# A change to a kernel

A Trainium2 kernel in raw Bass. Each change is traced through the code before it is run; then its result is given, and at the end why.

## The inputs

From the reference program:

~~~python
kernel_name = 'mk_xattn_ffn_d1_seqx_r2_6e91ce'
~~~

The reference program's inputs, by name, type and shape:

~~~text
x: float32 [8, 512, 1024]
ctx_2048: float32 [8, 512, 1024]
L0_xattn_time_decay: float32 [1024]
L0_xattn_time_first: float32 [1024]
L0_ffn_w_up: float32 [2048, 1024]
L0_ffn_w_down: float32 [1024, 2048]
~~~

## The kernel

This version passes the check below. Parts that the changes do not touch are left out, as marked.

~~~python
from contextlib import ExitStack
import numpy as np
import concourse.bass as bass
from concourse import mybir
F32 = mybir.dt.float32
BF16 = mybir.dt.bfloat16
ALU = mybir.AluOpType
ACT = mybir.ActivationFunctionType
AX_X = mybir.AxisListType.X
P = 128
EPS = 1e-5
QMAX = 127.0
LN_EXP_SET = 6
MAGIC = 1.5 * 2.0**23
def ffn_wkv_program(nc, x, ctx, time_decay, time_first, w_up, w_down, h128, h16i8, h8i16, ident, out):
    B, T, C = x.shape
    F = w_up.shape[0]
    TT = T // P
    CC = C // P
    FC = F // P
    LX = P // CC
    LH = P // FC
    MX = P // LX
    MH = P // LH
    HALF = C // 2
# ... lines 26 to 28 left out
    with es:
        def sb(name, shape, dt=F32):
            return es.enter_context(nc.sbuf_tensor(name, shape, dt))
        def sem(name):
            return es.enter_context(nc.semaphore(name))
        bank = [es.enter_context(nc.psum_tensor(f"bank{i}", [P, 512], F32)) for i in range(6)]
        bank67 = es.enter_context(nc.psum_tensor("bank67", [P, 1024], F32))
        bank += [bank67[:, 0:512], bank67[:, 512:1024]]
        wupT = sb("wupT", [P, MX, F], BF16)
        wdnT = sb("wdnT", [P, MH, C], BF16)
        arena = sb("arena", [P, 24576])
        kb = arena[:, 0:4096].rearrange("p (t c) -> p t c", t=TT)
        x2row = arena[:, 4096:8192].rearrange("p (t c) -> p t c", t=TT)
        resid = arena[:, 8192:12288].rearrange("p (t c) -> p t c", t=TT)
        dealt_x = arena[:, 12288:16384].rearrange("p (m t) -> p m t", m=MX)
        dealt_h = arena[:, 16384:24576].rearrange("p (m t) -> p m t", m=MH)
        qxT = sb("qxT", [P, MX, T], BF16)
        xr = sb("xr", [P, 2, TT, P])
        vr = sb("vr", [P, 2, TT, P])
# ... lines 48 to 57 left out
        hbuf = sb("hbuf", [P, 4 * T])
        hr = hbuf[:, :].rearrange("p (s t) -> p s t", s=4)
        q2T = hbuf[:, :].bitcast(BF16).rearrange("p (s m t) -> p s m t", s=2, m=MH)
        zh = sb("zh", [P, 3, T])
        junk = zx
# ... lines 63 to 73 left out
        (lnv, r0, vpe, nra, rstd, nmr, axm, sqx, lnx, stdx, mxx, invx, sx, rx, vx, nrx, beta, e2,
         m2, inv2, s2, gam, amx2, alpha) = (sm[:, i, :] for i in range(24))
        a2p = sb("a2p", [P, G2])
        wsum = sb("wsum", [P, 2, 16])
        wsc = sb("wsc", [P, 2, 4])
        names = (
            "dve_passed pool_passed const_in ch_in negs_ready ch_step w_in w_abs w_tot w_scale w_cmp w_tern w_turn w_out idb_done "
            "kx_in bn_done k_stats k_ln k_nr k_done "
            "kT_done vT_done ek_ready ev_done scan_done nd_done ln_done rec_ready y0_done y_done yrow_done "
            "x2_done x2Tp_done x2T_ready zxp_done zx_ready copied "
            "up_done relu_ready sq_done lowh_done zh_ready "
            "g2_done amax2 s2_ready step2 gam_ready q2_ready q2Tp_done q2T_ready down_done out_done stored "
            "gx_done sumsq_done lnx_done std_ready stepx sx_ready qx_ready qxTp_done qxT_ready rx_ready beta_step"
        ).split()
# ... lines 88 to 92 left out
        PER_H = [(FC - i + 2) // 3 for i in range(3)]
        hbm = {"x": x.rearrange("b (t p) c -> b p t c", p=P), "ctx": ctx.rearrange("b (t p) c -> b p t c", p=P),
               "out": out.rearrange("b (t p) c -> b p t c", p=P)}
        block = es.enter_context(nc.Block())
        def tern_tile(w, i):
            width = (C, F)[w]
            base = arena[:, 16384 + 1024 * (i % 2):16384 + 1024 * (i % 2) + width // 2]
            return base.bitcast(BF16)
        def cmp_tile(w, i):
            width = (C, F)[w]
            return arena[:, 18432 + 1024 * (i % 2):18432 + 1024 * (i % 2) + width // 2].bitcast(BF16)
        def iterations(eng, body):
            body(-1, True, False)
            with eng.Fori(0, B - 1) as b:
                body(b, True, True)
            body(B - 1, False, True)
        @block.sync
        def _(sp):
            for t, src in ((H128, h128), (H16I8, h16i8), (H8I16, h8i16), (idf, ident)):
                sp.dma_start(t[:, :], src).then_inc(s["const_in"], 16)
            with nc.allow_non_contiguous_dma("1024 channel constants, once"):
# ... lines 114 to 124 left out
            def load_rows(n):
                sp.dma_start(kb, hbm["x"][n]).then_inc(s["kx_in"], 16)
            def load_v(n, c):
                sp.dma_start(vr[:, c % 2], hbm["ctx"][n][:, :, c * P:(c + 1) * P]).then_inc(v_in[c % 2], 16)
            def load_x(n, c):
                sp.dma_start(xr[:, c % 2], hbm["x"][n][:, :, c * P:(c + 1) * P]).then_inc(x_in[c % 2], 16)
            def deal_x(f, c):
                sp.wait_ge(s["zx_ready"], CC * f + c + 1)
                sp.dma_start(dealt_x[c * LX:(c + 1) * LX],
                             zx[:, c % 2, :]).then_inc(dealx[c % 2], 16)
            def deal_h(b, j):
                sp.wait_ge(s["zh_ready"], FC * b + j + 1)
                sp.dma_start(dealt_h[j * LH:(j + 1) * LH],
                             zh[:, j % 3, :]).then_inc(dealh[j % 3], 16)
            load_rows(0)
            for c in range(2):
                load_v(0, c)
                load_x(0, c)
            def body(b, has_front, has_back):
                f = b + 1
                for c in range(CC):
                    if has_front and c + 2 < CC:
                        sp.wait_ge(s["vT_done"], CC * f + c + 1)
                        load_v(f, c + 2)
                    if has_back and c >= 1:
                        deal_h(b, 2 * c - 2)
                    if has_front and 1 <= c < CC - 1:
                        sp.wait_ge(s["x2_done"], CC * f + c)
                        load_x(f, c + 1)
                    if has_back and c >= 1:
                        deal_h(b, 2 * c - 1)
                    if has_front and c >= 2:
                        deal_x(f, c - 2)
                if has_front:
                    sp.wait_ge(s["kT_done"], CC * f + CC)
                    nxt = (b + 2) % B
                    load_rows(nxt)
                    sp.wait_ge(s["vT_done"], CC * f + CC)
                    load_v(nxt, 0)
                    load_v(nxt, 1)
                if has_back:
                    deal_h(b, FC - 2)
                    deal_h(b, FC - 1)
                if has_front:
                    deal_x(f, CC - 2)
                    deal_x(f, CC - 1)
                    sp.wait_ge(s["x2_done"], CC * f + CC)
                    load_x(nxt, 0)
                    load_x(nxt, 1)
                for t in range(TT):
                    if has_back:
                        sp.wait_ge(s["out_done"], 2 * TT * b + 2 * t + 2)
                        sp.dma_start(hbm["out"][b][:, t, :], resid[:, t, :]).then_inc(s["stored"], 16)
                    if has_front:
                        if has_back:
                            sp.wait_ge(s["stored"], 16 * (TT * b + t + 1))
                        sp.dma_start(resid[:, t, :], x2row[:, t, :]).then_inc(s["copied"], 16)
            iterations(sp, body)
            sp.wait_ge(s["stored"], 16 * TT * B)
# ... lines 184 to 188 left out
        def _(pe):
            ones = x2T[:, 0, 0:P]
            for w in range(2):
                n = (FC, CC)[w]
                pe.wait_ge(s["w_abs"], (16, 24)[w] + 1)
                pe.matmul(bank[w][:, 0:16], ones, wsum[:, w, :], start=True, stop=True).then_inc(s["w_tot"], 1)
                if w == 0:
                    pe.wait_ge(s["idb_done"], 1)
                for i in range(n):
                    pe.wait_ge(s["w_tern"], 16 * w + i + 1)
                    groups = (MX, MH)[w] // 8
                    for g in range(groups):
                        t = (i * groups + g)
# ... lines 202 to 205 left out
                        row = tern_tile(w, i)
                        view = row.rearrange("p (h l m) -> p m h l", h=(CC, FC)[w], m=(MX, MH)[w])
                        for m in range(8):
                            mm = pe.transpose(dst[:, m * P:(m + 1) * P], view[:, 8 * g + m], idb[:, :])
                        mm.then_inc(s["w_turn"], 1)
            def turn_kv(f, c):
                kbank, vbank = (2, 3) if c == 0 else (4, 5)
                if c == 0:
                    pe.wait_ge(s["k_done"], TT * f + TT)
                else:
                    pe.wait_ge(s["ek_ready"], CC * f + c)
                if c == 1:
                    pe.wait_ge(s["ev_done"], CC * f + 1)
                pe.wait_ge(v_in[c % 2], 16 * (CC // 2 * f + c // 2 + 1))
                for t in range(TT):
                    mm = pe.transpose(bank[kbank][:, t * P:(t + 1) * P], kb[:, t, c * P:(c + 1) * P], idf[:, :])
                mm.then_inc(s["kT_done"], 1)
                if c >= 1:
                    pe.wait_ge(s["ev_done"], CC * f + c)
                for t in range(TT):
                    mm = pe.transpose(bank[vbank][:, t * P:(t + 1) * P], vr[:, c % 2, t, :], idf[:, :])
                mm.then_inc(s["vT_done"], 1)
            def turn_y(f, c):
                pe.wait_ge(s["y_done"], CC * f + c + 1)
                if 2 <= c < CC - 1:
                    pe.wait_ge(s["zx_ready"], CC * f + c - 1)
                elif c == CC - 1:
                    pe.wait_ge(s["zx_ready"], CC * f + c - 1)
                for t in range(TT):
                    mm = pe.transpose(bank[6][:, t * P:(t + 1) * P], yT[:, t * P:(t + 1) * P], idf[:, :])
                mm.then_inc(s["yrow_done"], 1)
            def turn_x2(f, c):
                pe.wait_ge(s["x2_done"], CC * f + c + 1)
                if c >= 1:
                    pe.wait_ge(s["x2T_ready"], CC * f + c)
                for t in range(TT):
                    mm = pe.transpose(bank[7][:, t * P:(t + 1) * P], x2row[:, t, c * P:(c + 1) * P], idf[:, :])
                mm.then_inc(s["x2Tp_done"], 1)
            def low_x(f, c):
                where = 6 if c < CC - 2 else 4 + (c - (CC - 2))
                pe.wait_ge(s["x2T_ready"], CC * f + c + 1)
                pe.matmul(bank[where][:, :], H128[:, :], x2T[:, c % 2, :], start=True, stop=True)\
                    .then_inc(s["zxp_done"], 1)
            def up(b, j):
                if j == 0:
                    pe.wait_ge(s["qxT_ready"], 2 * TT * b + 2 * TT)
                if j >= 2:
                    pe.wait_ge(s["relu_ready"], FC * b + j - 1)
                for m in range(MX):
                    mm = pe.matmul(bank[j % 2][:, :], wupT[:, m, j * P:(j + 1) * P], qxT[:, m, :],
                                   start=(m == 0), stop=(m == MX - 1))
                mm.then_inc(s["up_done"], 1)
            def low_h(b, j):
                pe.wait_ge(s["sq_done"], FC * b + j + 1)
                if j >= 2:
                    pe.wait_ge(s["zh_ready"], FC * b + j - 1)
                pe.matmul(bank[2 + j % 2][:, :], H128[:, :], hr[:, j % 4, :], start=True, stop=True)\
                    .then_inc(s["lowh_done"], 1)
            def high_h(b, t):
                if t == 0:
                    for i in range(3):
                        pe.wait_ge(dealh[i], 16 * PER_H[i] * b + 16 * PER_H[i])
                for g in range(G2):
                    if t >= 1:
                        pe.wait_ge(s["q2_ready"], G2 * TT * b + G2 * (t - 1) + g + 1)
                    for m in range(4):
                        mm = pe.matmul(bank[g][:, m * P:(m + 1) * P],
                                       dealt_h[:, 4 * g + m, t * P:(t + 1) * P], H16I8[:, :],
                                       start=True, stop=True)
                    mm.then_inc(s["g2_done"], 1)
            def high_x(f, t):
                if t == 0:
                    for i in range(2):
                        pe.wait_ge(dealx[i], 8 * CC * f + 8 * CC)
                else:
                    pe.wait_ge(s["qx_ready"], 2 * TT * f + 2 * t)
                for m in range(MX):
                    mm = pe.matmul(bank67[:, m * P:(m + 1) * P], dealt_x[:, m, t * P:(t + 1) * P],
                                   H8I16[:, :], start=True, stop=True)
                mm.then_inc(s["gx_done"], 1)
            def turn_qx(f, b, t, h, has_back):
                pe.wait_ge(s["qx_ready"], 2 * TT * f + 2 * t + h + 1)
                if h == 0 and has_back:
                    pe.wait_ge(s["q2T_ready"], G2 * TT * b + G2 * t + G2)
                if h == 1 or t >= 1:
                    pe.wait_ge(s["qxT_ready"], 2 * TT * f + 2 * t + h)
                for m in range(4):
                    mm = pe.transpose(bank[5][:, m * P:(m + 1) * P], qx[:, h, m * P:(m + 1) * P], idf[:, :])
                mm.then_inc(s["qxTp_done"], 1)
            def turn_q2(b, f, t, g, has_front):
                pe.wait_ge(s["q2_ready"], G2 * TT * b + G2 * t + g + 1)
                if g >= 1 or t >= 1:
                    pe.wait_ge(s["q2T_ready"], G2 * TT * b + G2 * t + g)
                if g == 0 and t >= 1 and has_front:
                    pe.wait_ge(s["qxT_ready"], 2 * TT * f + 2 * t)
                for m in range(4):
                    mm = pe.transpose(bank[5][:, m * P:(m + 1) * P], q2[:, g, m * P:(m + 1) * P], idf[:, :])
                mm.then_inc(s["q2Tp_done"], 1)
            def down(b, t, h, m0, m1):
                if m0 == 0:
                    if h == 0:
                        pe.wait_ge(s["q2T_ready"], G2 * TT * b + G2 * t + G2)
                    if t >= 1 or h >= 1:
                        pe.wait_ge(s["out_done"], 2 * TT * b + 2 * t + h)
                for m in range(m0, m1):
                    mm = pe.matmul(bank[4][:, :], q2T[:, t % 2, m, :], wdnT[:, m, h * HALF:(h + 1) * HALF],
                                   start=(m == 0), stop=(m == MH - 1), skip_group_check=True)
                if m1 == MH:
                    mm.then_inc(s["down_done"], 1)
            pe.wait_ge(s["w_out"], 32)
            def body(b, has_front, has_back):
                f = b + 1
                if has_front:
                    turn_kv(f, 0)
                for c in range(CC):
                    if has_back:
                        up(b, 2 * c)
                    if has_front and c + 1 < CC:
                        turn_kv(f, c + 1)
                    if has_front and c >= 1:
                        turn_y(f, c - 1)
                    if has_back and c >= 1:
                        low_h(b, 2 * c - 2)
                    if has_back:
                        up(b, 2 * c + 1)
                    if has_front and c >= 1:
                        turn_x2(f, c - 1)
                    if has_back and c >= 1:
                        low_h(b, 2 * c - 1)
                    if has_front and c >= 2:
                        low_x(f, c - 2)
                if has_back:
                    low_h(b, FC - 2)
                if has_front:
                    turn_y(f, CC - 1)
                if has_back:
                    low_h(b, FC - 1)
                if has_front:
                    low_x(f, CC - 2)
                    turn_x2(f, CC - 1)
                    low_x(f, CC - 1)
                for t in range(TT):
                    if has_back:
                        high_h(b, t)
                    if has_front and t >= 1:
                        turn_qx(f, b, t - 1, 0, has_back)
                    if has_back and t >= 1:
                        down(b, t - 1, 0, 0, MH)
                    if has_front and t >= 1:
                        turn_qx(f, b, t - 1, 1, has_back)
                    if has_front:
                        high_x(f, t)
                    for g in range(G2):
                        if has_back:
                            turn_q2(b, f, t, g, has_front)
                            if t >= 1:
                                down(b, t - 1, 1, 4 * g, 4 * g + 4)
                if has_front:
                    turn_qx(f, b, TT - 1, 0, has_back)
                    turn_qx(f, b, TT - 1, 1, has_back)
                if has_back:
                    down(b, TT - 1, 0, 0, MH)
                    down(b, TT - 1, 1, 0, MH)
            iterations(pe, body)
        @block.scalar
        def _(act):
            act.add_instruction(mybir.InstLoadActFuncSet(name=nc.get_next_instruction_name(),
                                                         engine=mybir.EngineType.Activation,
                                                         act_func_set_id=LN_EXP_SET))
            for w in range(2):
                width = (C, F)[w]
                n = (FC, CC)[w]
                act.wait_ge(s["w_in"], (128, 192)[w])
                for i in range(1, n, 2):
                    scrap = front[:, (i // 2) * width // 2:(i // 2 + 1) * width // 2].bitcast(BF16)
                    act.activation(scrap, arena[:, i * width:(i + 1) * width], ACT.Abs,
                                   accum_out=wsum[:, w, i:i + 1]).then_inc(s["w_abs"], 1)
                groups = (MX, MH)[w] // 8
                for i in range(n):
                    for g in range(groups):
                        total = 16 * w + i * groups + g
                        act.wait_ge(s["w_turn"], total + 1)
                        src = bank[2 + total % 2][:, :].bitcast(BF16).rearrange("p (m l) -> p m l", m=8)
                        dst = (wupT, wdnT)[w][:, 8 * g:8 * g + 8, i * P:(i + 1) * P]
                        act.activation(dst, src, ACT.Copy).then_inc(s["w_out"], 1)
            act.wait_ge(s["ch_in"], 32)
# ... lines 392 to 398 left out
            def ln_rows(n):
                act.wait_ge(s["k_stats"], n + 1)
                act.activation(lnv, vpe, ACT.Ln).then_inc(s["k_ln"], 1)
                act.wait_ge(s["k_ln"], 2 * n + 1)
                act.activation(r0, lnv, ACT.Exp, scale=-0.5).then_inc(s["k_ln"], 1)
            def exp_k(f, c):
                act.wait_ge(s["kT_done"], CC * f + c + 1)
                if c >= 2:
                    act.wait_ge(s["nd_done"], CC * f + c - 1)
                act.activation(e[:, c % 2, 1, :], bank[2 if c == 0 else 4][:, :], ACT.Exp,
                               bias=negs[:, c:c + 1]).then_inc(s["ek_ready"], 1)
            def recip(f, c):
                act.wait_ge(s["nd_done"], CC * f + c + 1)
                if c >= 1:
                    act.wait_ge(s["y0_done"], CC * f + c)
                act.activation(rec, nd[:, 1, :], ACT.Ln, scale=esneg[:, c:c + 1]).then_inc(s["ln_done"], 1)
                act.wait_ge(s["ln_done"], CC * f + c + 1)
                act.activation(rec, rec, ACT.Exp, scale=-1.0, bias=negs[:, c:c + 1]).then_inc(s["rec_ready"], 1)
            def x2T_out(f, c):
                act.wait_ge(s["x2Tp_done"], CC * f + c + 1)
                if c >= 2:
                    act.wait_ge(s["zxp_done"], CC * f + c - 1)
                act.activation(x2T[:, c % 2, :], bank[7][:, :], ACT.Copy).then_inc(s["x2T_ready"], 1)
            def zx_out(f, c):
                act.wait_ge(s["zxp_done"], CC * f + c + 1)
                if c >= 2:
                    act.wait_ge(dealx[c % 2], 8 * CC * f + 16 * (c // 2))
                where = 6 if c < CC - 2 else 4 + (c - (CC - 2))
                act.activation(zx[:, c % 2, :], bank[where][:, :], ACT.Copy).then_inc(s["zx_ready"], 1)
            def relu(b, j):
                act.wait_ge(s["up_done"], FC * b + j + 1)
                if j >= 4:
                    act.wait_ge(s["lowh_done"], FC * b + j - 3)
                act.activation(hr[:, j % 4, :], bank[j % 2][:, :], ACT.Relu).then_inc(s["relu_ready"], 1)
            def zh_out(b, j):
                act.wait_ge(s["lowh_done"], FC * b + j + 1)
                if j >= 3:
                    act.wait_ge(dealh[j % 3], 16 * PER_H[j % 3] * b + 16 * (j // 3))
                act.activation(zh[:, j % 3, :], bank[2 + j % 2][:, :], ACT.Copy).then_inc(s["zh_ready"], 1)
            def quant_h(b, t):
                act.wait_ge(s["s2_ready"], TT * b + t + 1)
                for g in range(G2):
                    act.activation(q2[:, g, :], bank[g][:, :], ACT.Copy, scale=s2[:, t:t + 1], bias=MAGIC)\
                        .then_inc(s["q2_ready"], 1)
            def q2T_out(b, t, g):
                act.wait_ge(s["q2Tp_done"], G2 * TT * b + G2 * t + g + 1)
                if t >= 2 and g == 0:
                    act.wait_ge(s["down_done"], 2 * TT * b + 2 * (t - 1))
                act.activation(q2T[:, t % 2, 4 * g:4 * g + 4, :],
                               bank[5][:, :].rearrange("p (m t) -> p m t", m=4), ACT.Copy, bias=-MAGIC)\
                    .then_inc(s["q2T_ready"], 1)
            def sumsq_x(f, t):
                act.wait_ge(s["stepx"], 3 * (TT * f + t) + 1)
                act.activation(junk.rearrange("p a t -> p (a t)")[:, 1:C], bank67[:, 1:C], ACT.Square,
                               accum_out=sqx[:, t:t + 1]).then_inc(s["sumsq_done"], 1)
                act.wait_ge(s["sumsq_done"], TT * f + t + 1)
                act.activation(lnx[:, t:t + 1], sqx[:, t:t + 1], ACT.Ln, scale=1.0 / C**2, bias=EPS)\
                    .then_inc(s["lnx_done"], 1)
                act.wait_ge(s["lnx_done"], TT * f + t + 1)
                act.activation(stdx[:, t:t + 1], lnx[:, t:t + 1], ACT.Exp, scale=0.5).then_inc(s["std_ready"], 1)
            def quant_x(f, t):
                act.wait_ge(s["sx_ready"], TT * f + t + 1)
                act.activation(qx[:, 0, 0:1], bank[6][:, 0:1], ACT.Copy, scale=0.0, bias=MAGIC)
                act.activation(qx[:, 0, 1:512], bank[6][:, 1:512], ACT.Copy, scale=sx[:, t:t + 1], bias=MAGIC)\
                    .then_inc(s["qx_ready"], 1)
                act.activation(qx[:, 1, :], bank[7][:, :], ACT.Copy, scale=sx[:, t:t + 1], bias=MAGIC)\
                    .then_inc(s["qx_ready"], 1)
            ln_rows(0)
            def body(b, has_front, has_back):
                f = b + 1
                if has_front:
                    exp_k(f, 0)
                for c in range(CC):
                    if has_back:
                        relu(b, 2 * c)
                    if has_front and c + 1 < CC:
                        exp_k(f, c + 1)
                    if has_back and c >= 1:
                        zh_out(b, 2 * c - 2)
                    if has_back:
                        relu(b, 2 * c + 1)
                    if has_front:
                        recip(f, c)
                    if has_front and c >= 1:
                        x2T_out(f, c - 1)
                    if has_back and c >= 1:
                        zh_out(b, 2 * c - 1)
                    if has_front and c >= 2:
                        zx_out(f, c - 2)
                if has_back:
                    zh_out(b, FC - 2)
                    zh_out(b, FC - 1)
                if has_front:
                    zx_out(f, CC - 2)
                    x2T_out(f, CC - 1)
                    zx_out(f, CC - 1)
                    for i in range(2):
                        act.wait_ge(dealx[i], 8 * CC * f + 8 * CC)
                for t in range(TT):
                    if has_back:
                        quant_h(b, t)
                    if has_front:
                        sumsq_x(f, t)
                    if has_back:
                        q2T_out(b, t, 0)
                        q2T_out(b, t, 1)
                    if has_front:
                        quant_x(f, t)
                    if has_back:
                        q2T_out(b, t, 2)
                        q2T_out(b, t, 3)
                    if has_front and t == 1:
                        ln_rows(b + 2)
                if has_front:
                    act.activation(rx, lnx, ACT.Exp, scale=-0.5).then_inc(s["rx_ready"], 1)
            iterations(act, body)
        @block.vector
        def _(dve):
            dve.memset(x2T[:, 0, 0:P], 1.0).then_inc(s["w_abs"], 1)
            dve.memset(wsum[:, 1, CC:16], 0.0)
            dve.wait_ge(s["const_in"], 64)
# ... lines 520 to 524 left out
            for w in range(2):
                width = (C, F)[w]
                n = (FC, CC)[w]
                dve.wait_ge(s["w_in"], (128, 192)[w])
                for i in range(0, n, 2):
                    dve.tensor_reduce(wsum[:, w, i:i + 1], arena[:, i * width:(i + 1) * width], AX_X, ALU.add,
                                      apply_absolute_value=True).then_inc(s["w_abs"], 1)
                dve.wait_ge(s["w_tot"], w + 1)
                scale, half, nhalf, per = (wsc[:, w, k:k + 1] for k in range(4))
                k = 4 * w
                dve.tensor_reduce(scale, bank[w][:, 0:16], AX_X, ALU.add).then_inc(s["w_scale"], 1)
                dve.wait_ge(s["w_scale"], k + 1)
                dve.tensor_scalar(scale, scale, 1.0 / (C * F), EPS, ALU.mult, ALU.max).then_inc(s["w_scale"], 1)
                dve.wait_ge(s["w_scale"], k + 2)
                dve.tensor_scalar(half, scale, 0.5, None, ALU.mult)
                dve.tensor_scalar(nhalf, scale, -0.5, None, ALU.mult).then_inc(s["w_scale"], 1)
                dve.tensor_scalar(per, scale, 1.0 / (QMAX * (32.0, 1.0)[w]), None, ALU.mult)\
                    .then_inc(s["w_scale"], 1)
                dve.wait_ge(s["w_scale"], k + 4)
                for i in range(n):
# ... lines 545 to 550 left out
                    dve.wait_ge(s["w_cmp"], 16 * w + i + 1)
                    dve.scalar_tensor_tensor(out=tern_tile(w, i), in0=tile, scalar=half, in1=cmp_tile(w, i),
                                             op0=ALU.is_gt, op1=ALU.subtract).then_inc(s["w_tern"], 1)
            wdn_per = wsc[:, 1, 3:4]
            wup_per = wsc[:, 0, 3:4]
            def row_stats(n, lo, hi):
                if lo == 0:
                    dve.wait_ge(s["kx_in"], 16 * n + 16)
                for t in range(lo, hi):
                    for h in range(2):
                        dve.bn_stats(stats[:, t, h, :], kb[:, t, h * 512:(h + 1) * 512]).then_inc(s["bn_done"], 1)
                dve.wait_ge(s["bn_done"], 3 * TT * n + 3 * lo + 2 * (hi - lo))
                dve.sem_inc(s["dve_passed"], 1)
                for t in range(lo, hi):
                    dve.bn_aggr(mv[:, t, :], stats[:, t, :, :].rearrange("p h s -> p (h s)")).then_inc(s["bn_done"], 1)
            def row_var(n):
                dve.wait_ge(s["bn_done"], 3 * TT * n + 3 * TT)
                dve.tensor_scalar(vpe, mv[:, :, 1], EPS, None, ALU.add).then_inc(s["k_stats"], 1)
            def newton(r, v, tmp, dst, chain, base):
                dve.tensor_tensor(tmp, r, r, ALU.mult).then_inc(chain, 1)
                dve.wait_ge(chain, base + 1)
                dve.tensor_tensor(tmp, tmp, v, ALU.mult).then_inc(chain, 1)
                dve.wait_ge(chain, base + 2)
                dve.tensor_scalar(tmp, tmp, -0.5, 1.5, ALU.mult, ALU.add).then_inc(chain, 1)
                dve.wait_ge(chain, base + 3)
                dve.tensor_tensor(dst, r, tmp, ALU.mult).then_inc(chain, 1)
                dve.wait_ge(chain, base + 4)
            def row_scale(n):
                dve.wait_ge(s["k_ln"], 2 * n + 2)
                newton(r0, vpe, nra, rstd, s["k_nr"], 5 * n + 1)
                dve.scalar_tensor_tensor(out=nmr, in0=mv[:, :, 0], scalar=-1.0, in1=rstd, op0=ALU.mult,
                                         op1=ALU.mult).then_inc(s["k_nr"], 1)
            def add_y(f, c):
                dve.wait_ge(s["yrow_done"], CC * f + c + 1)
                dve.wait_ge(x_in[c % 2], 16 * (CC // 2 * f + c // 2 + 1))
                dve.tensor_tensor(x2row[:, :, c * P:(c + 1) * P], xr[:, c % 2, :, :],
                                  bank[6][:, :].rearrange("p (t c) -> p t c", t=TT), ALU.subtract)\
                    .then_inc(s["x2_done"], 1)
            def wkv(f, c):
                d = decay[:, c:c + 1].to_broadcast([P, T])
                slot = e[:, c % 2]
                dve.wait_ge(s["ek_ready"], CC * f + c + 1)
                dve.wait_ge(s["vT_done"], CC * f + c + 1)
                dve.tensor_tensor(slot[:, 0, :], slot[:, 1, :], bank[3 if c == 0 else 5][:, :], ALU.mult)\
                    .then_inc(s["ev_done"], 1)
                dve.tensor_tensor_scan(st[:, 1, 1:T + 1], d, slot[:, 1, :], 0.0, ALU.mult, ALU.add)\
                    .then_inc(s["scan_done"], 1)
                dve.wait_ge(s["ev_done"], CC * f + c + 1)
                dve.tensor_tensor_scan(st[:, 0, 1:T + 1], d, slot[:, 0, :], 0.0, ALU.mult, ALU.add)\
                    .then_inc(s["scan_done"], 1)
                dve.tensor_copy(st[:, :, 0:1], slot[:, :, 0:1]).then_inc(s["scan_done"], 1)
                dve.wait_ge(s["scan_done"], 3 * (CC * f + c + 1))
                dve.scalar_tensor_tensor(out=nd, in0=slot, scalar=gain[:, c:c + 1], in1=st[:, :, 0:T],
                                         op0=ALU.mult, op1=ALU.add).then_inc(s["nd_done"], 1)
                if c >= 1:
                    add_y(f, c - 1)
                dve.wait_ge(s["rec_ready"], CC * f + c + 1)
                dve.tensor_tensor(nd, nd, rec.unsqueeze(1).to_broadcast([P, 2, T]), ALU.mult)\
                    .then_inc(s["y0_done"], 1)
                dve.wait_ge(s["y0_done"], CC * f + c + 1)
                if c >= 1:
                    dve.wait_ge(s["yrow_done"], CC * f + c)
                dve.scalar_tensor_tensor(out=yT, in0=nd[:, 1, :], scalar=2.0, in1=nd[:, 0, :],
                                         op0=ALU.subtract, op1=ALU.mult).then_inc(s["y_done"], 1)
            def scale_h(b, t):
                for g in range(G2):
                    dve.wait_ge(s["g2_done"], G2 * TT * b + G2 * t + g + 1)
                    dve.tensor_reduce(a2p[:, g:g + 1], bank[g][:, :], AX_X, ALU.max, apply_absolute_value=True)\
                        .then_inc(s["amax2"], 1)
                col = slice(t, t + 1)
                n = 3 * (TT * b + t)
                dve.wait_ge(s["amax2"], G2 * TT * b + G2 * t + G2)
                dve.tensor_reduce(amx2[:, col], a2p[:, :], AX_X, ALU.max).then_inc(s["step2"], 1)
                dve.wait_ge(s["step2"], n + 1)
                dve.tensor_tensor(m2[:, col], amx2[:, col], e2[:, col], ALU.max).then_inc(s["step2"], 1)
                dve.wait_ge(s["step2"], n + 2)
                dve.reciprocal(inv2[:, col], m2[:, col]).then_inc(s["step2"], 1)
                dve.wait_ge(s["step2"], n + 3)
                dve.tensor_scalar(s2[:, col], inv2[:, col], QMAX, None, ALU.mult).then_inc(s["s2_ready"], 1)
                dve.scalar_tensor_tensor(out=gam[:, col], in0=m2[:, col], scalar=wdn_per, in1=beta[:, col],
                                         op0=ALU.mult, op1=ALU.mult).then_inc(s["gam_ready"], 1)
            def scale_x(f, t):
# ... lines 633 to 645 left out
            def qxT_out(f, t, h):
                dve.wait_ge(s["qxTp_done"], 2 * TT * f + 2 * t + h + 1)
                dve.tensor_scalar(qxT[:, 4 * h:4 * h + 4, t * P:(t + 1) * P],
                                  bank[5][:, :].rearrange("p (m t) -> p m t", m=4), -MAGIC, None, ALU.add)\
                    .then_inc(s["qxT_ready"], 1)
            def residual(b, t, h):
                if t == 0 and h == 0:
                    dve.wait_ge(s["copied"], 16 * TT * b + 16 * TT)
                if h == 0:
                    dve.wait_ge(s["gam_ready"], TT * b + t + 1)
                dve.wait_ge(s["down_done"], 2 * TT * b + 2 * t + h + 1)
                half = resid[:, t, h * HALF:(h + 1) * HALF]
                dve.scalar_tensor_tensor(out=half, in0=bank[4][:, :], scalar=gam[:, t:t + 1], in1=half,
                                         op0=ALU.mult, op1=ALU.add).then_inc(s["out_done"], 1)
            def token_scales(f):
                dve.wait_ge(s["rx_ready"], f + 1)
                n = 10 * f
                ch = s["beta_step"]
                dve.tensor_scalar(vx, sqx, 1.0 / C**2, EPS, ALU.mult, ALU.add).then_inc(ch, 1)
                dve.wait_ge(ch, n + 1)
                newton(rx, vx, nrx, vx, ch, n + 1)
                dve.scalar_tensor_tensor(out=alpha, in0=mxx, scalar=wup_per, in1=vx, op0=ALU.mult,
                                         op1=ALU.mult).then_inc(ch, 1)
                dve.wait_ge(ch, n + 6)
                dve.tensor_tensor(beta, alpha, alpha, ALU.mult).then_inc(ch, 1)
                dve.wait_ge(ch, n + 7)
                dve.tensor_scalar(beta, beta, F**-0.5, None, ALU.mult).then_inc(ch, 1)
                dve.wait_ge(ch, n + 8)
                dve.reciprocal(e2, beta).then_inc(ch, 1)
                dve.wait_ge(ch, n + 9)
                dve.tensor_scalar(e2, e2, EPS, None, ALU.mult).then_inc(ch, 1)
                dve.wait_ge(ch, n + 10)
            dve.wait_ge(s["ch_step"], 4)
            row_stats(0, 0, TT)
            row_var(0)
            row_scale(0)
            def body(b, has_front, has_back):
                f = b + 1
                if has_front:
                    for c in range(CC):
                        if c == 0:
                            if not isinstance(f, int) or f >= 1:
                                dve.wait_ge(s["copied"], 16 * TT * f)
                        wkv(f, c)
                    add_y(f, CC - 1)
                for t in range(TT):
                    if has_back:
                        scale_h(b, t)
                    if has_front and t >= 1:
                        qxT_out(f, t - 1, 0)
                    if has_back and t >= 1:
                        residual(b, t - 1, 0)
                    if has_front and t >= 1:
                        qxT_out(f, t - 1, 1)
                    if has_front:
                        scale_x(f, t)
                        if t == 0:
                            row_stats(b + 2, 0, 2)
                        if t == 1:
                            row_stats(b + 2, 2, 4)
                            row_var(b + 2)
                        if t == 2:
                            row_scale(b + 2)
                    if has_back and t >= 1:
                        residual(b, t - 1, 1)
                if has_front:
                    qxT_out(f, TT - 1, 0)
                    qxT_out(f, TT - 1, 1)
                if has_back:
                    residual(b, TT - 1, 0)
                    residual(b, TT - 1, 1)
                if has_front:
                    token_scales(f)
            iterations(dve, body)
        @block.gpsimd
        def _(pool):
            def normalise(n):
                pool.wait_ge(s["k_nr"], 5 * n + 6)
                pool.sem_inc(s["pool_passed"], 1)
                for t in range(TT):
                    pool.tensor_scalar(kb[:, t, :], kb[:, t, :], rstd[:, t:t + 1], nmr[:, t:t + 1],
                                       ALU.mult, ALU.add).then_inc(s["k_done"], 1)
            normalise(0)
            def body(b, has_front, has_back):
                if has_back:
                    for j in range(FC):
                        pool.wait_ge(s["relu_ready"], FC * b + j + 1)
                        pool.tensor_tensor(hr[:, j % 4, :], hr[:, j % 4, :], hr[:, j % 4, :], ALU.mult)\
                            .then_inc(s["sq_done"], 1)
                if has_front:
                    normalise(b + 2)
            iterations(pool, body)
_INS = ["x", "ctx_2048", "L0_xattn_time_decay", "L0_xattn_time_first", "L0_ffn_w_up", "L0_ffn_w_down"]
def _hadamard(n):
    h = np.ones((1, 1), np.float32)
    while h.shape[0] < n:
        h = np.block([[h, h], [h, -h]])
    return h
def kernel(**inputs):
    import numpy as _np
# ... lines 746 to 754 left out
    args = [nc.dram_tensor(n + "_dram", a.shape, _mybir.dt.from_np(a.dtype), kind="ExternalInput").ap()
            for n, a in arrays.items()]
    shape = arrays["x"].shape
    args.append(nc.dram_tensor("out_dram", shape, _mybir.dt.float32, kind="ExternalOutput").ap())
    ffn_wkv_program(nc, *args)
    r = _run(nc, [{n + "_dram": a for n, a in arrays.items()}], core_ids=[0])
    return r.results[0]["out_dram"]
~~~

## The check

Each version is built for the chip and then run in the instruction-level simulator with its race detector on. The run must end, and the outputs must be finite and agree with the reference within bounds. A version can fail by a data race, a semaphore race, a deadlock, NaN or inf, wrong values, a read of memory that it has not written, or a refusal by the build. The simulator fills memory that was never written with NaN and refuses most reads of bytes that still belong to an earlier tile.

## Change 1, to the kernel above

~~~diff
--- before.py
+++ after.py
@@ -101,6 +101,11 @@
         def cmp_tile(w, i):
             width = (C, F)[w]
             return arena[:, 18432 + 1024 * (i % 2):18432 + 1024 * (i % 2) + width // 2].bitcast(BF16)
+        UPS = [range(0, 3), range(3, 6), range(6, 8), range(8, 10), range(10, 12), range(12, 14), range(14, 16),
+               range(0)]
+        LOWS = [range(0)] + UPS[:-1]
+        def nth(chunks, k):
+            return chunks[k:k + 1]
         def iterations(eng, body):
             body(-1, True, False)
             with eng.Fori(0, B - 1) as b:
@@ -146,13 +151,13 @@
                     if has_front and c + 2 < CC:
                         sp.wait_ge(s["vT_done"], CC * f + c + 1)
                         load_v(f, c + 2)
-                    if has_back and c >= 1:
-                        deal_h(b, 2 * c - 2)
+                    for j in nth(LOWS[c], 0) if has_back else ():
+                        deal_h(b, j)
                     if has_front and 1 <= c < CC - 1:
                         sp.wait_ge(s["x2_done"], CC * f + c)
                         load_x(f, c + 1)
-                    if has_back and c >= 1:
-                        deal_h(b, 2 * c - 1)
+                    for j in LOWS[c][1:] if has_back else ():
+                        deal_h(b, j)
                     if has_front and c >= 2:
                         deal_x(f, c - 2)
                 if has_front:
@@ -162,9 +167,6 @@
                     sp.wait_ge(s["vT_done"], CC * f + CC)
                     load_v(nxt, 0)
                     load_v(nxt, 1)
-                if has_back:
-                    deal_h(b, FC - 2)
-                    deal_h(b, FC - 1)
                 if has_front:
                     deal_x(f, CC - 2)
                     deal_x(f, CC - 1)
@@ -246,13 +248,15 @@
                 pe.wait_ge(s["x2T_ready"], CC * f + c + 1)
                 pe.matmul(bank[where][:, :], H128[:, :], x2T[:, c % 2, :], start=True, stop=True)\
                     .then_inc(s["zxp_done"], 1)
-            def up(b, j):
+            def up(b, j, has_front):
                 if j == 0:
                     pe.wait_ge(s["qxT_ready"], 2 * TT * b + 2 * TT)
                 if j >= 2:
                     pe.wait_ge(s["relu_ready"], FC * b + j - 1)
+                if j == 1 and not has_front:
+                    pe.wait_ge(s["out_done"], 2 * TT * b)
                 for m in range(MX):
-                    mm = pe.matmul(bank[j % 2][:, :], wupT[:, m, j * P:(j + 1) * P], qxT[:, m, :],
+                    mm = pe.matmul(bank[(j + 1) % 2][:, :], wupT[:, m, j * P:(j + 1) * P], qxT[:, m, :],
                                    start=(m == 0), stop=(m == MX - 1))
                 mm.then_inc(s["up_done"], 1)
             def low_h(b, j):
@@ -302,13 +306,14 @@
                     mm = pe.transpose(bank[5][:, m * P:(m + 1) * P], q2[:, g, m * P:(m + 1) * P], idf[:, :])
                 mm.then_inc(s["q2Tp_done"], 1)
             def down(b, t, h, m0, m1):
+                where = 0 if t == TT - 1 and h == 1 else 4
                 if m0 == 0:
                     if h == 0:
                         pe.wait_ge(s["q2T_ready"], G2 * TT * b + G2 * t + G2)
-                    if t >= 1 or h >= 1:
+                    if (t >= 1 or h >= 1) and where == 4:
                         pe.wait_ge(s["out_done"], 2 * TT * b + 2 * t + h)
                 for m in range(m0, m1):
-                    mm = pe.matmul(bank[4][:, :], q2T[:, t % 2, m, :], wdnT[:, m, h * HALF:(h + 1) * HALF],
+                    mm = pe.matmul(bank[where][:, :], q2T[:, t % 2, m, :], wdnT[:, m, h * HALF:(h + 1) * HALF],
                                    start=(m == 0), stop=(m == MH - 1), skip_group_check=True)
                 if m1 == MH:
                     mm.then_inc(s["down_done"], 1)
@@ -318,29 +323,29 @@
                 if has_front:
                     turn_kv(f, 0)
                 for c in range(CC):
-                    if has_back:
-                        up(b, 2 * c)
+                    ups, lows = (UPS[c], LOWS[c]) if has_back else (range(0), range(0))
+                    for j in nth(ups, 0):
+                        up(b, j, has_front)
                     if has_front and c + 1 < CC:
                         turn_kv(f, c + 1)
+                    for j in nth(lows, 0):
+                        low_h(b, j)
                     if has_front and c >= 1:
                         turn_y(f, c - 1)
-                    if has_back and c >= 1:
-                        low_h(b, 2 * c - 2)
-                    if has_back:
-                        up(b, 2 * c + 1)
+                    for j in nth(ups, 1):
+                        up(b, j, has_front)
+                    for j in nth(lows, 1):
+                        low_h(b, j)
                     if has_front and c >= 1:
                         turn_x2(f, c - 1)
-                    if has_back and c >= 1:
-                        low_h(b, 2 * c - 1)
+                    for j in nth(ups, 2):
+                        up(b, j, has_front)
+                    for j in nth(lows, 2):
+                        low_h(b, j)
                     if has_front and c >= 2:
                         low_x(f, c - 2)
-                if has_back:
-                    low_h(b, FC - 2)
                 if has_front:
                     turn_y(f, CC - 1)
-                if has_back:
-                    low_h(b, FC - 1)
-                if has_front:
                     low_x(f, CC - 2)
                     turn_x2(f, CC - 1)
                     low_x(f, CC - 1)
@@ -360,12 +365,16 @@
                             turn_q2(b, f, t, g, has_front)
                             if t >= 1:
                                 down(b, t - 1, 1, 4 * g, 4 * g + 4)
+                if has_back:
+                    down(b, TT - 1, 0, 0, MH)
                 if has_front:
                     turn_qx(f, b, TT - 1, 0, has_back)
+                if has_back:
+                    down(b, TT - 1, 1, 0, MH // 2)
+                if has_front:
                     turn_qx(f, b, TT - 1, 1, has_back)
                 if has_back:
-                    down(b, TT - 1, 0, 0, MH)
-                    down(b, TT - 1, 1, 0, MH)
+                    down(b, TT - 1, 1, MH // 2, MH)
             iterations(pe, body)
         @block.scalar
         def _(act):
@@ -429,7 +438,7 @@
                 act.wait_ge(s["up_done"], FC * b + j + 1)
                 if j >= 4:
                     act.wait_ge(s["lowh_done"], FC * b + j - 3)
-                act.activation(hr[:, j % 4, :], bank[j % 2][:, :], ACT.Relu).then_inc(s["relu_ready"], 1)
+                act.activation(hr[:, j % 4, :], bank[(j + 1) % 2][:, :], ACT.Relu).then_inc(s["relu_ready"], 1)
             def zh_out(b, j):
                 act.wait_ge(s["lowh_done"], FC * b + j + 1)
                 if j >= 3:
@@ -469,25 +478,27 @@
                 if has_front:
                     exp_k(f, 0)
                 for c in range(CC):
-                    if has_back:
-                        relu(b, 2 * c)
+                    ups, lows = (UPS[c], LOWS[c]) if has_back else (range(0), range(0))
+                    for j in nth(ups, 0):
+                        relu(b, j)
                     if has_front and c + 1 < CC:
                         exp_k(f, c + 1)
-                    if has_back and c >= 1:
-                        zh_out(b, 2 * c - 2)
-                    if has_back:
-                        relu(b, 2 * c + 1)
+                    for j in nth(lows, 0):
+                        zh_out(b, j)
+                    for j in nth(ups, 1):
+                        relu(b, j)
                     if has_front:
                         recip(f, c)
+                    for j in nth(lows, 1):
+                        zh_out(b, j)
                     if has_front and c >= 1:
                         x2T_out(f, c - 1)
-                    if has_back and c >= 1:
-                        zh_out(b, 2 * c - 1)
+                    for j in nth(ups, 2):
+                        relu(b, j)
+                    for j in nth(lows, 2):
+                        zh_out(b, j)
                     if has_front and c >= 2:
                         zx_out(f, c - 2)
-                if has_back:
-                    zh_out(b, FC - 2)
-                    zh_out(b, FC - 1)
                 if has_front:
                     zx_out(f, CC - 2)
                     x2T_out(f, CC - 1)
@@ -497,16 +508,16 @@
                 for t in range(TT):
                     if has_back:
                         quant_h(b, t)
-                    if has_front:
-                        sumsq_x(f, t)
                     if has_back:
                         q2T_out(b, t, 0)
                         q2T_out(b, t, 1)
                     if has_front:
-                        quant_x(f, t)
+                        sumsq_x(f, t)
                     if has_back:
                         q2T_out(b, t, 2)
                         q2T_out(b, t, 3)
+                    if has_front:
+                        quant_x(f, t)
                     if has_front and t == 1:
                         ln_rows(b + 2)
                 if has_front:
@@ -580,13 +591,15 @@
                 newton(r0, vpe, nra, rstd, s["k_nr"], 5 * n + 1)
                 dve.scalar_tensor_tensor(out=nmr, in0=mv[:, :, 0], scalar=-1.0, in1=rstd, op0=ALU.mult,
                                          op1=ALU.mult).then_inc(s["k_nr"], 1)
-            def add_y(f, c):
+            def add_y(f, c, has_back):
+                if c == 0 and has_back:
+                    dve.wait_ge(s["copied"], 16 * TT * f)
                 dve.wait_ge(s["yrow_done"], CC * f + c + 1)
                 dve.wait_ge(x_in[c % 2], 16 * (CC // 2 * f + c // 2 + 1))
                 dve.tensor_tensor(x2row[:, :, c * P:(c + 1) * P], xr[:, c % 2, :, :],
                                   bank[6][:, :].rearrange("p (t c) -> p t c", t=TT), ALU.subtract)\
                     .then_inc(s["x2_done"], 1)
-            def wkv(f, c):
+            def wkv(f, c, has_back):
                 d = decay[:, c:c + 1].to_broadcast([P, T])
                 slot = e[:, c % 2]
                 dve.wait_ge(s["ek_ready"], CC * f + c + 1)
@@ -603,7 +616,7 @@
                 dve.scalar_tensor_tensor(out=nd, in0=slot, scalar=gain[:, c:c + 1], in1=st[:, :, 0:T],
                                          op0=ALU.mult, op1=ALU.add).then_inc(s["nd_done"], 1)
                 if c >= 1:
-                    add_y(f, c - 1)
+                    add_y(f, c - 1, has_back)
                 dve.wait_ge(s["rec_ready"], CC * f + c + 1)
                 dve.tensor_tensor(nd, nd, rec.unsqueeze(1).to_broadcast([P, 2, T]), ALU.mult)\
                     .then_inc(s["y0_done"], 1)
@@ -655,7 +668,8 @@
                     dve.wait_ge(s["gam_ready"], TT * b + t + 1)
                 dve.wait_ge(s["down_done"], 2 * TT * b + 2 * t + h + 1)
                 half = resid[:, t, h * HALF:(h + 1) * HALF]
-                dve.scalar_tensor_tensor(out=half, in0=bank[4][:, :], scalar=gam[:, t:t + 1], in1=half,
+                where = 0 if t == TT - 1 and h == 1 else 4
+                dve.scalar_tensor_tensor(out=half, in0=bank[where][:, :], scalar=gam[:, t:t + 1], in1=half,
                                          op0=ALU.mult, op1=ALU.add).then_inc(s["out_done"], 1)
             def token_scales(f):
                 dve.wait_ge(s["rx_ready"], f + 1)
@@ -683,11 +697,8 @@
                 f = b + 1
                 if has_front:
                     for c in range(CC):
-                        if c == 0:
-                            if not isinstance(f, int) or f >= 1:
-                                dve.wait_ge(s["copied"], 16 * TT * f)
-                        wkv(f, c)
-                    add_y(f, CC - 1)
+                        wkv(f, c, has_back)
+                    add_y(f, CC - 1, has_back)
                 for t in range(TT):
                     if has_back:
                         scale_h(b, t)
@@ -708,11 +719,12 @@
                             row_scale(b + 2)
                     if has_back and t >= 1:
                         residual(b, t - 1, 1)
+                if has_back:
+                    residual(b, TT - 1, 0)
                 if has_front:
                     qxT_out(f, TT - 1, 0)
                     qxT_out(f, TT - 1, 1)
                 if has_back:
-                    residual(b, TT - 1, 0)
                     residual(b, TT - 1, 1)
                 if has_front:
                     token_scales(f)
~~~

### Trace

1. Hunks in diff order.
 - New tables `UPS`, `LOWS`, `nth`.
 - SP: `deal_h` follows `LOWS[c]`; the two tail deals go.
 - PE `up`: bank `(j + 1) % 2`; a new `out_done` wait for j == 1 without a front.
 - PE `down`: bank 0 for t=3, h=1, without the `out_done` wait.
 - PE body: up/low order changes, and the tail interleaves `down` with `turn_qx`.
 - ACT: `relu` bank swap, new relu/zh order, `sumsq_x` and `quant_x` each moved behind a pair of `q2T_out`.
 - DVE: the `copied` wait moves from before `wkv` to `add_y(c=0)`; `residual` bank 0; `residual(3,0)` moves ahead of the last `qxT_out` pair.

2. Tables. With CC=8, FC=16, TT=4 (from 4096 = TT·C and the layouts), `UPS` is 0-2, 3-5, 6-7, 8-9, 10-11, 12-13, 14-15, empty. `LOWS` is the same shifted by one, so c=1..7 covers 0..15. Every j is issued once and in order on SP, PE and ACT, and Pool squares in order. Without a back, `UPS[c], LOWS[c]` become empty ranges. The removed tail calls for FC-2 and FC-1 are `LOWS[7]` = 14, 15. Counts stay whole.

3. Can the h pipeline deadlock? At c=0 PE issues up 0, `turn_kv(1)`, up 1, up 2; up 2 needs `relu_ready` ≥ 16b+1, which is relu 0, first on ACT. ACT then has exp_k(1), relu 1, recip(0), relu 2; recip(0) needs only `wkv(0)` up to `nd_done`, fed by turn_kv(0).
 At c=1 PE has up 3 (relu 1), turn_kv(2), low 0 (sq 0), turn_y(0), up 4 (relu 2), low 1, turn_x2(0), up 5 (relu 3), low 2 (zh 0). ACT has relu 3, exp_k(2), zh 0, relu 4 (`lowh_done` ≥ 16b+1), recip(1), zh 1, x2T_out(0), relu 5 (low 1), zh 2. Each wait names something earlier.
 At c=2, low 3 needs zh 1, low 4 zh 2, low 5 zh 3, which ACT issues before its relu 7. At c=4, up 10 needs relu 8 and relu 10 needs low 6, both from c=3. At c=7, low 14 needs zh 12 and low 15 zh 13, from c=6. No cycle.

4. Deals against `zh`. `zh_out(j)` waits on deal j-3. SP at c=1 does deal 0, then `x2_done` ≥ 8f+1, then deals 1 and 2; ACT at c=2 wants deals 0, 1, 2 for zh 3, 4, 5. The x2 wait is met by `add_y(0)` inside `wkv(1)`, which needs turn_y(0) at PE c=1. At c=4, zh 8 needs deal 5 from SP c=2. Thus the deals always precede. Per-slot thresholds `16 * PER_H[...] * b + 16 * (j // 3)` see the same order per semaphore, and deal j is issued only after zh j, which waited for deal j-3, so two deals never share a semaphore in flight.

5. Banks 2 and 3: `low_h(b, 0)` is now before `turn_y(f, 0)`. Could it overwrite bank 2 or 3 while the kv reader is active? turn_kv(f,1), earlier on PE, waits `ek_ready` ≥ 8f+1 (exp_k(0) read bank 2) and `ev_done` ≥ 8f+1 (wkv(0) read bank 3). Closed by `if c == 1: pe.wait_ge(s["ev_done"], CC * f + 1)`.

6. Bank 0, the new use. `down(b,3,1)` writes it after `turn_q2(b,3,3)` waited `q2_ready` for every g, so quant_h has left bank 0, and scale_h before it by `s2_ready`. The skipped `out_done` wait protected bank 4 only; `q2T_ready` was waited in `down(b,3,0)`.
 The group is split into m 0-7 and 8-15 with transposes into bank 5 between. The Trainium skill states that a first matmul clears the bits of its own bank only, so bank 0 keeps accumulating. `down_done` rises only at m1 == MH.

7. Who stops up 1 of the next body from overwriting bank 0 before `residual(b,3,1)` has read it? Up 0 goes to bank 1, safe after quant_h.
 With a front, PE runs turn_kv(f,1) between up 0 and up 1, and it waits for `ev_done` of wkv(f,0), issued on DVE after the residual. The Trainium skill gives VectorE a strict FIFO, and its drain holds the next op until the pipe empties; moreover `token_scales` waits on its own chain between the two. That orders the PSUM read.
 Without a front (b=B-1), the new wait asks 8(B-1), exactly the out_done total of the B-1 earlier backs; none of body B-1's residuals can have run yet. The first back has a front and no earlier down.
 At the other end, up 15 and relu 15 use bank 0; `high_h(b,0)` waits all `dealh`, hence zh 15, hence relu 15.

8. Bank 4: residual(b,3,0) reads it, and with a front the next writer turn_kv(f,1) carries the same `ev_done` wait. `low_x(6)`'s reader, zx_out(6), precedes quant_h on ACT, and down(0,0) waits `q2T_ready`.
 Bank 5: turn_qx(3,0) waits all q2T of t=3 and `qxT_ready` 8f+6; turn_qx(3,1) waits 8f+7.

9. Tail order. PE: down(3,0), turn_qx(3,0), half down, turn_qx(3,1), other half. DVE: residual(2,1), residual(3,0), qxT(3,0), qxT(3,1), residual(3,1). down(3,0) asks `out_done` 8b+6, which residual(2,1) meets; residual(3,0) asks down_done 8b+7; qxT(3,0) feeds turn_qx(3,1). SP's final wait 8b+8 keeps its meaning. No crossing.

10. ACT quantisation order: does `sumsq_x(t)` behind q2T 0 and 1 close a ring? `turn_q2(t,0)` waits `qxT_ready` 8f+2t, and `down(t-1,1)` waits residual(t-1,0); DVE issues both before scale_x(t). `high_x(t)` precedes turn_q2 on PE and wants quant_x(t-1), already issued. turn_q2(t,3) waits q2T(t,2), behind sumsq(t), which waits `stepx` from scale_x(t), fed by `gx_done`. scale_x is partly left out; its visible partners are sumsq and quant_x, neither needing later PE work.
 Buffers: quant_x(t) rewrites `qx` after `sx_ready`, issued on DVE after qxT(t-1,1), so both transposes have read it.

11. `hbuf` alias: q2T slot 1 covers hr slots 2 and 3. relu 2 writes slot 2 after up 2, which PE issues after down(b-1,3,1); matmuls complete in program order. Closed by `up_done`. Before q2T_out, low_h 15 precedes turn_q2 on PE and had waited `sq_done`.

12. The moved `copied` wait guards `x2row`, first written in `add_y(f,0)`, where the wait now stands with 64f. Bodies -1..b-1 add 64 each, so exactly f·64; later increments need `x2_done` 8f+8. `wkv(f,0)` before it touches e, st and nd, and yT after turn_y(7) via add_y(7)'s `yrow_done`; none is shown inside the copy's x2row or resid. With f=0, `has_back` is false. SP's earlier copies need only work of the earlier bodies, such as finished residuals and their stores, so no deadlock.

13. Forecast. No unordered access or cycle appears. The riskiest new access is up 1 writing bank 0 after residual(3,1), closed by `ev_done` in turn_kv(f,1) with a front and by `out_done` without one. The version is expected to pass.

Verdict before the run: it passes the check (chance of passing: 90 in 100).

### Result

The version passed the check.

## Why change 1 passed

A near version failed with a data race:

~~~text
PsumBankConflict: PSUM bank conflict (core 0): DVE READ(bank0) and the earlier PE WRITE(bank0) both use PSUM bank 0, partitions 0-31, and nothing orders them: the earlier instruction is PE instruction #1074 and engine DVE is only synchronized with PE instructions through #1058.
Prior Instruction I-1050 :  PE Matmult out=[dt.float32@bank0_set:[[512, 128], [1, 512]]] in=[dt.bfloat16@qxT_set+3584:[[4096, 128], [1, 512]], dt.bfloat16@wupT_set+14336:[[16384, 128], [1, 128]]] start_tensor_calc=False stop_tensor_calc=True tile_size=(128, 128) tile_position=(0, 0)  update:S[up_done]++1
[cut]
~~~

From that version to this one:

~~~diff
--- before.py
+++ after.py
@@ -249,11 +249,13 @@
                 pe.matmul(bank[where][:, :], H128[:, :], x2T[:, c % 2, :], start=True, stop=True)\
                     .then_inc(s["zxp_done"], 1)
-            def up(b, j):
+            def up(b, j, has_front):
                 if j == 0:
                     pe.wait_ge(s["qxT_ready"], 2 * TT * b + 2 * TT)
                 if j >= 2:
                     pe.wait_ge(s["relu_ready"], FC * b + j - 1)
+                if j == 1 and not has_front:
+                    pe.wait_ge(s["out_done"], 2 * TT * b)
                 for m in range(MX):
-                    mm = pe.matmul(bank[j % 2][:, :], wupT[:, m, j * P:(j + 1) * P], qxT[:, m, :],
+                    mm = pe.matmul(bank[(j + 1) % 2][:, :], wupT[:, m, j * P:(j + 1) * P], qxT[:, m, :],
                                    start=(m == 0), stop=(m == MX - 1))
                 mm.then_inc(s["up_done"], 1)
@@ -324,5 +326,5 @@
                     ups, lows = (UPS[c], LOWS[c]) if has_back else (range(0), range(0))
                     for j in nth(ups, 0):
-                        up(b, j)
+                        up(b, j, has_front)
                     if has_front and c + 1 < CC:
                         turn_kv(f, c + 1)
@@ -332,5 +334,5 @@
                         turn_y(f, c - 1)
                     for j in nth(ups, 1):
-                        up(b, j)
+                        up(b, j, has_front)
                     for j in nth(lows, 1):
                         low_h(b, j)
@@ -338,5 +340,5 @@
                         turn_x2(f, c - 1)
                     for j in nth(ups, 2):
-                        up(b, j)
+                        up(b, j, has_front)
                     for j in nth(lows, 2):
                         low_h(b, j)
@@ -437,5 +439,5 @@
                 if j >= 4:
                     act.wait_ge(s["lowh_done"], FC * b + j - 3)
-                act.activation(hr[:, j % 4, :], bank[j % 2][:, :], ACT.Relu).then_inc(s["relu_ready"], 1)
+                act.activation(hr[:, j % 4, :], bank[(j + 1) % 2][:, :], ACT.Relu).then_inc(s["relu_ready"], 1)
             def zh_out(b, j):
                 act.wait_ge(s["lowh_done"], FC * b + j + 1)
~~~

The easiest break is bank 0, the new home of `down(b, 3, 1)`. DVE reads it in `residual(b, 3, 1)`, while PE may already run the next body's `up`.

In that next body, b+1, `up` with j = 0 waits only for `qxT_ready` 8(b+1)+8, which DVE raises before that residual. In the near version `bank[j % 2]` sends j = 0 to bank 0. The message fits: the prior matmul has `qxT_set+3584` (7·512) and `wupT_set+14336` (7·2048 + 0·128), so it is m = 7 of up 0, writing bank0. The DVE read is not named; it is likely `residual(b, 3, 1)`.

Here `bank[(j + 1) % 2]` in `up` and `relu` puts up 0 in bank 1, which `q2_ready` has released. Up 1 takes bank 0. With a front it stands behind `turn_kv(f, 1)`, whose `ev_done` ≥ 8f+1 comes from `wkv(f, 0)`, after the residual on DVE's FIFO. Without a front, `pe.wait_ge(s["out_done"], 2 * TT * b)` asks for all 8b residuals.

The rule is in the message and the Trainium skill's PSUM page: two engines on one bank and quadrant must be ordered.

On a chip. No chip run of this version is shown, and a pass in the simulator leaves that open.

The trace in hindsight. The forecast was right. Step 7 decided it: it found both orderings of up 1 behind the bank 0 read, and that up 0 uses bank 1.

Step 7 overstates one thing: "its drain holds the next op until the pipe empties". The Trainium skill's VectorE page adds that a next op that is not held starts earlier, so the order rests on strict FIFO. The `token_scales` waits name `rx_ready` and `beta_step`, not `out_done`.

The recounted thresholds 8b+6, 8f+7, 8(B-1) and 64f stand. Step 10 rests partly on left-out `scale_x`, which issues `sx_ready` and `stepx` unseen. The pass settles, for the checker, the ring doubts of steps 3, 9 and 10 and the bank doubts of steps 5 to 8.

To carry over. When an accumulator moves to another PSUM bank and its release wait is dropped, find the first writer of that bank in the next loop body, and in the last body without the other half, and name the wait that puts it after the read.
